# A change to a kernel

A Trainium2 kernel in raw Bass. Each change is traced through the code before it is run; then its result is given, and at the end why.

## The inputs

From the reference program:

~~~python
kernel_name = 'mk_seq_postln_d1_jaxref_r8_41e9c8'
~~~

The reference program's inputs, by name, type and shape:

~~~text
L0_attn_x: float32 [1, 2048, 128]
L0_attn_Wq: float32 [128, 128]
L0_attn_Wk: float32 [128, 128]
L0_attn_Wv: float32 [128, 128]
L0_ffn_wqkv: float32 [2, 128, 1536]
L0_ffn_q_scale: float32 [2, 64]
L0_ffn_k_scale: float32 [2, 64]
L0_ffn_wo: float32 [2, 512, 128]
L0_ffn_ln_g: float32 [2, 128]
L0_ffn_ln_b: float32 [2, 128]
L0_ffn_w1: float32 [2, 128, 682]
L0_ffn_b1: float32 [2, 682]
L0_ffn_w2: float32 [2, 341, 128]
L0_ffn_b2: float32 [2, 128]
~~~

## The kernel

This version passes the check below. Parts that the changes do not touch are left out, as marked.

~~~python
import concourse.bass as bass
from concourse import mybir
from contextlib import ExitStack
import numpy as np
P = 128
N = 2048
TILES = N // P
D = 128
DEPTH = 2
HEADS = 8
DH = 64
PAIRS = HEADS // 2
WINDOW = 64
INNER = HEADS * DH
HID = int(D * 4 * 2 / 3)
CHUNKS = [(c, min(P, HID - c)) for c in range(0, HID, P)]
GROUP = 512
GROUPS = N // GROUP
AHEAD = 5
NEG = -3.0e38
EPS = 1e-5
NORM_BANK = (1, 2, 3, 7)
NORM_PARTS = (slice(0, 14), slice(14, 16))
HALVES = ((0, 64), (64, 128))
def build(nc, x, w_qkv1, rope1, w_qkv, q_scale, k_scale, w_o, ln_g, ln_b, w_1, b_1, w_2, b_2, xpos, out):
# ... lines 26 to 32 left out
    with ctx:
        def sb(name, shape, dt=F):
            return ctx.enter_context(nc.sbuf_tensor(name, shape, dt))
        def sem(name):
            return ctx.enter_context(nc.semaphore(name))
        ident = sb("ident", [P, P])
# ... lines 39 to 51 left out
        b1 = sb("b1", [P, DEPTH, 2, len(CHUNKS)])
# ... lines 53 to 55 left out
        x0 = sb("x0", [P, N + 1])
        xa = sb("xa", [P, N + 1])
        xb = sb("xb", [P, N + 1])
        flat = scaled[:].rearrange("p a s t d -> p (a s t d)")
        x_tok = flat[:, 0:N].rearrange("p (t d) -> p t d", d=D)
# ... lines 61 to 64 left out
        rope = arena[:, 0:2 * N].rearrange("p (a n) -> p a n", a=2)
        xt, qt, kt = (arena[:, N * a:N * (a + 1)] for a in (2, 3, 4))
        v1 = arena[:, 5 * N:6 * N].rearrange("p (t d) -> p t d", d=D)
        vx = arena[0:1, 6 * N:7 * N].rearrange("p (t d) -> p t d", d=D)
        rope_tmp = arena[:, 7 * N:7 * N + 2 * GROUP].rearrange("p (a n) -> p a n", a=2)
        stats = sb("stats", [P, TILES, 6])
        mean_var = sb("mean_var", [P, TILES, 2])
        std = sb("std", [P, TILES])
        rstd = sb("rstd", [P, TILES])
        nmax = sb("nmax", [P, 2])
        bias = sb("bias", [P, 2])
# ... lines 76 to 84 left out
        pbuf = big[:, 0:2 * N].rearrange("p (u n) -> p u n", u=2)
        ptb = big[:, 2 * N:2 * N + 1024].rearrange("p (b n) -> p b n", b=2)
        ptx = big[:, 2 * N + 1024:2 * N + 1152]
# ... lines 88 to 99 left out
        eps = sb("eps", [P, 1])
        hc, rs, hn, sqf = (arena[:, N * a:N * (a + 1)] for a in range(4))
        ge, gu = big[:, 0:len(CHUNKS) * GROUP], big[:, N:N + len(CHUNKS) * GROUP]
        hn_hi, hn_lo, gu_hi, gu_lo = (nc.alloc_sbuf_tensor_at(f"{n}", [P, N], R, offset=arena_at + 4 * N * (4 + a))
                                      for a, n in enumerate(("hn_hi", "hn_lo", "gu_hi", "gu_lo")))
        fin = arena[:, 0:N]
        y_out = arena[:, N:2 * N].rearrange("p (t d) -> p t d", d=D)
        ps = ctx.enter_context(nc.psum_tensor("ps", [P, 8, 512], F))
# ... lines 108 to 114 stand in the diff
        s_vx = [sem(f"v1_rows_moved_{j}") for j in range(GROUPS)]
        s_s1, s_m1, s_b1, s_e1 = sem("scores1"), sem("max1"), sem("bias1"), sem("exp1")
        s_t1, s_pv1, s_ri1, s_o1 = sem("p1_transposed"), sem("out1"), sem("rinv1"), sem("res1")
        s_te1 = {"scalar": sem("pt1_saved_by_scalar"), "vector": sem("pt1_saved_by_vector")}
        s_bs, s_ba, s_sd, s_rd, s_ln1 = sem("bn_stats"), sem("bn_aggr"), sem("std_made"), sem("rstd_made"), sem("normed")
        s_ve, s_eps = sem("var_eps"), sem("eps_made")
        s_x0p, s_x0, s_xac = sem("x0_in_psum"), sem("x0_saved"), sem("xa_copied")
        s_hs, s_hl, s_proj, s_sq, s_qs, s_vsv, s_ks, s_ss = [sem(n) for n in (
            "hs_high_staged", "hs_low_staged", "qkv_in_psum", "squared", "q_saved", "v_saved", "k_saved", "sumsq_made")]
        s_nm, s_nq, s_nr = sem("norm_clipped"), sem("norm_rooted"), sem("norm_inverted")
        s_qn, s_tc, s_ts, s_qr = sem("qk_normed"), sem("times_cos"), sem("times_sin"), sem("qk_rotated")
        s_tt, s_kev, s_qev = sem("qk_transposed"), sem("kt_saved"), sem("qt_saved")
        s_s, s_mx, s_exp, s_inv, s_pn = [sem(n) for n in (
            "scores", "score_max", "score_exp", "exp_inv", "probs")]
        s_pt, s_pte, s_pv, s_oe, s_y, s_xb = [sem(n) for n in (
            "probs_transposed", "pt_saved", "pv_in_psum", "ot_saved", "attn_y", "xb_made")]
        s_vout = [sem("v_written_0"), sem("v_written_1")]
        s_vst = [sem("v_staged_0"), sem("v_staged_1")]
        s_cp, s_hc, s_sqf, s_vp2, s_ln, s_rs, s_hr, s_hn = [sem(n) for n in (
            "centred_in_psum", "centred_saved", "centred_squared", "var_in_psum", "var_log", "rstd_row", "hn_scaled", "hn_made")]
        s_g, s_a, s_ge, s_gu, s_y2, s_xf = [sem(n) for n in (
# ... lines 136 to 142 stand in the diff
        def tiles_in_pairs(eng, first, loop_from, loop_to, last, step):
            for t in range(first, loop_from):
                step(t, t % 2)
            with eng.Fori(loop_from // 2, loop_to // 2) as pair:
                for u in range(2):
# ... lines 148 to 153 left out
        def keys1(i):
            return min(P * (i + 1) + 1, N)
# ... lines 156 to 158 left out
        for i in range(TILES):
            lots = [list(range(k, min(k + 4, i + 1))) for k in range(0, i + 1, 4)]
            lots += [None] * (keys1(i) > P * (i + 1))
            for n, keys in enumerate(lots):
# ... lines 163 to 172 left out
        def save1(eng, copy, lot):
            _, keys, who, _ = LOTS[lot]
            eng.wait_ge(s_t1, lot + 1)
            after(eng, s_pv1, lot - 1)
            if keys is None:
                ins = copy(ptx[0:1, :], ps[0:1, 4 + lot % 2, 0:P])
            else:
                m = P * len(keys)
                ins = copy(ptb[:, lot % 2, 0:m], ps[:, 4 + lot % 2, 0:m])
            ins.then_inc(s_te1[who], 1)
# ... lines 183 to 185 left out
        def _(sp):
            for j in range(GROUPS):
                sp.dma_start(x_tok[:, 4 * j:4 * j + 4, :], x.rearrange("b (t p) d -> p (b t) d", p=P)[:, 4 * j:4 * j + 4, :]).then_inc(s_x[j], 16)
                if j == 0:
                    sp.dma_start(w1st[:], w_qkv1.rearrange("a p e -> p a e")).then_inc(s_w1st, 16)
            for j in range(GROUPS):
                part = slice(GROUP * j, GROUP * (j + 1))
                sp.dma_start(rope[:, :, part], rope1.rearrange("a p n -> p a n")[:, :, part]).then_inc(s_rope[j], 16)
# ... lines 194 to 197 left out
            for l in range(DEPTH):
# ... lines 199 to 205 left out
                for j, v in enumerate((ln_g, ln_b, b_2)):
# ... lines 207 to 214 left out
            sp.wait_ge(s_x0p, GROUPS)
            load_tables()
            for l in range(DEPTH):
# ... lines 218 to 223 left out
                def stage(t, u):
                    T = TILES * l + t
                    after(sp, s_pv, T - 1)
# ... lines 227 to 230 left out
                if l + 1 < DEPTH:
# ... lines 232 to 234 left out
                if l + 1 < DEPTH:
                    sp.wait_ge(s_qr, TILES * (l + 1))
                    load_tables()
            for j in range(GROUPS):
                sp.wait_ge(s_fo, 4 * (j + 1))
                sp.dma_start(out.rearrange("b (t p) d -> p (b t) d", p=P)[:, 4 * j:4 * j + 4, :],
                             y_out[:, 4 * j:4 * j + 4, :]).then_inc(s_out, 16)
            sp.wait_ge(s_out, 16 * GROUPS)
        @block.gpsimd
        def _(pool):
            g = nc.gpsimd
            steps = [0]
            def chain(ins):
                steps[0] += 1
                ins.then_inc(s_cchain, 1)
                pool.wait_ge(s_cchain, steps[0])
            chain(g.memset(ident[:], 0.0))
# ... lines 252 to 257 stand in the diff
            chain(g.memset(average[:], 1.0 / D))
            chain(g.tensor_scalar(centre[:], ident[:], -1.0 / D, None, ALU.add))
            for m in (mask2, mask2_first):
                chain(g.memset(m[:], 0.0))
                for a, b in HALVES:
                    for w in range(2):
                        for half in range(2):
                            own = half == w
                            v = m[a:b, :, w, half, :]
                            chain(g.affine_select(out=v, in_=v, compare_op=ALU.is_ge, fill=NEG, base=0,
                                                  pattern=[[0, 2], [-1 if own else 1, WINDOW]],
                                                  channel_multiplier=1 if own else -1))
# ... lines 270 to 278 stand in the diff
                splits[0] += 1
                pool.wait_ge(s_wsplit, splits[0])
                g.tensor_tensor(lo, w, hi.bitcast(F), ALU.subtract).then_inc(semaphore, 1)
            def split_wqkv(l):
                pool.wait_ge(s_wqkv, 16 * (l + 1))
                after(pool, s_proj, 3 * TILES * l)
                split(wqkv_hi[:], wqkv_lo[:], wqkv[:], s_wq)
            def split_w12(l):
                pool.wait_ge(s_wrest, 16 * 28)
                after(pool, s_y2, GROUPS * l)
                split(w1_hi[:], w1_lo[:], w1[:, l], s_w12)
                for c, (o, m) in enumerate(CHUNKS):
# ... lines 291 to 294 left out
            for l in range(DEPTH):
                src = xa if l else x0
                if l:
                    pool.wait_ge(s_xf, 2 * GROUPS * l)
                else:
                    pool.wait_ge(s_x0, 2 * GROUPS)
                def stage_h(t, u):
                    T = TILES * l + t
                    after(pool, s_proj, 3 * (T - 1))
                    g.tensor_copy(hs_hi[:, u, :], src[:, bass.ds(P * t, P)]).then_inc(s_hs, 1)
                tiles_in_pairs(pool, 0, 2, TILES, TILES, stage_h)
                def scale_tables(t):
                    row = bass.ds(t, 1)
                    cos, sin = (scaled[:, c, :, row, :].rearrange("p s o d -> p s (o d)") for c in range(2))
                    g.tensor_tensor(cos, cos, qkscale[:, l], ALU.mult).then_inc(s_scaled, 1)
                    for h in range(2):
                        o, i = slice(32 * h, 32 * h + 32), slice(32 * (1 - h), 32 * (1 - h) + 32)
                        g.tensor_tensor(sin[:, :, o], sin[:, :, o], qkscale[:, l, :, i], ALU.mult).then_inc(s_scaled, 1)
# ... lines 313 to 317 left out
                def front(t, T):
                    pool.wait_ge(s_scaled, 3 * T + 3)
                    pool.wait_ge(s_qn, T + 1)
                    after(pool, s_tt, 2 * T)
                    g.tensor_tensor(tc.rearrange("p (s h) d -> p s h d", s=2), qn.rearrange("p (s h) d -> p s h d", s=2),
                                    scaled[:, 0, :, bass.ds(t, 1), :].to_broadcast([P, 2, HEADS, DH]),
                                    ALU.mult).then_inc(s_tc, 1)
                def step(t, u):
# ... lines 326 to 328 left out
                    if not (isinstance(t, int) and t < 0):
                        pool.wait_ge(s_inv, T + 1)
                        after(pool, s_pt, 2 * T)
                        g.tensor_tensor(pr.rearrange("p (b k) -> p b k", b=8), sc[u].rearrange("p (b k) -> p b k", b=8),
                                        sinv[:, :, None].to_broadcast([P, 8, P]), ALU.mult).then_inc(s_pn, 1)
# ... lines 334 to 336 left out
                if l + 1 < DEPTH:
                    split_wqkv(l + 1)
                for j in range(GROUPS):
                    part = slice(GROUP * j, GROUP * (j + 1))
# ... lines 341 to 347 stand in the diff
                    part = slice(GROUP * j + h, GROUP * (j + 1) + h)
                    g.tensor_tensor(fin[a:b, GROUP * j:GROUP * (j + 1)], xa[a:b, part], x0[a:b, part],
                                    ALU.add).then_inc(s_fs, 1)
# ... lines 351 to 357 stand in the diff
                if t % 4 == 3:
                    ins.then_inc(s_xtp, 1)
            pe.wait_ge(s_w1st, 16)
            def project1(j):
                pe.wait_ge(s_xt, j + 1)
                after(pe, s_v, j)
# ... lines 364 to 368 left out
                for s in range(2):
                    after(pe, s_rsn, 2 * j + s - 1)
                    for r in range(2):
                        ins = mm(ps[:, 4 + 2 * s + r, :], w1st[:, 2 * s + r, :], xt[:, GROUP * j:GROUP * (j + 1)],
                                 start=True, stop=True)
                    ins.then_inc(s_qkp, 1)
                pe.wait_ge(s_rsn, 2 * j + 1)
                for a in range(4):
                    t = 4 * j + a
# ... lines 378 to 383 stand in the diff
                d, e = P * i, min(P * (i + 1), n)
                masked = (d // 512, (n - 1) // 512)
                for c in range(0, n, 512):
                    m = min(512, n - c)
                    mm(ps[:, c // 512, 0:m], qt[:, P * i:P * (i + 1)], kt[:, c:c + m], start=True,
                       stop=c // 512 not in masked, skip_group_check=True)
                ins = mm(ps[:, d // 512, d % 512:d % 512 + P], ident_bf[:], mask1[:, 0:P], start=False, stop=True, skip_group_check=True)
                if n > e:
                    ins = mm(ps[:, e // 512, e % 512:e % 512 + 1], ident_bf[:], mask1[:, P:P + 1], start=False, stop=True, skip_group_check=True)
                ins.then_inc(s_s1, 1)
            def transpose1(lot):
# ... lines 395 to 397 left out
                if keys is None:
                    ins = tr(ps[0:1, bank, 0:P], pbuf[:, i % 2, P * (i + 1):P * (i + 1) + 1], ident[:])
                else:
                    for a, k in enumerate(keys):
                        ins = tr(ps[:, bank, P * a:P * (a + 1)], pbuf[:, i % 2, P * k:P * (k + 1)], ident[:])
                ins.then_inc(s_t1, 1)
            def product1(lot):
                i, keys, _, _ = LOTS[lot]
                await_saved1(pe, lot)
                if keys is None:
                    pe.wait_ge(s_vx[(i + 1) // 4], 16)
                    ins = mm(ps[:, 6 + i % 2, 0:P], ptx[0:1, :], vx[0:1, i + 1, :], start=False, stop=True)
                else:
                    for a, k in enumerate(keys):
                        ins = mm(ps[:, 6 + i % 2, 0:P], ptb[:, lot % 2, P * a:P * (a + 1)], v1[:, k, :],
                                 start=k == 0, stop=lot == ends1[i] - 1 and a == len(keys) - 1)
                ins.then_inc(s_pv1, 1)
            def output1(i):
# ... lines 416 to 423 left out
                after(pe, s_o1, i - 1)
# ... lines 425 to 439 left out
            for t in range(TILES):
                pe.wait_ge(s_ln1, t + 1)
                ins = tr(ps[:, t // 4, P * (t % 4):P * (t % 4 + 1)], x_tok[:, t, :], ident[:])
                if t % 4 == 3:
                    ins.then_inc(s_x0p, 1)
            for l in range(DEPTH):
                pe.wait_ge(s_wq, l + 1)
                if l == 0:
                    pe.wait_ge(s_x0, 2 * GROUPS)
                def project(t, u):
# ... lines 450 to 454 left out
                    for a in range(3):
                        part = slice(INNER * a, INNER * (a + 1))
                        mm(ps[:, 3 * u + a, :], hs_hi[:, u, :], wqkv_hi[:, part], start=True, stop=False)
                        mm(ps[:, 3 * u + a, :], hs_hi[:, u, :], wqkv_lo[:, part], start=False, stop=False)
                        mm(ps[:, 3 * u + a, :], hs_lo[:, u, :], wqkv_hi[:, part], start=False, stop=True).then_inc(s_proj, 1)
# ... lines 460 to 462 left out
                def transposes(t, T, u):
# ... lines 464 to 466 left out
                    for s, bank in ((1, 0), (0, 1)):
                        for g in range(PAIRS):
                            c = INNER * s + P * g
                            ins = tr(ps[:, bank, P * g:P * (g + 1)], qr[:, c:c + P], ident[:])
                        ins.then_inc(s_tt, 1)
                def scores(t, T, u):
# ... lines 473 to 478 left out
                    for b in range(2):
# ... lines 480 to 485 left out
                        for g in (2 * b, 2 * b + 1):
                            for w, keys in enumerate((even, odd)):
                                c = 256 * (g % 2) + P * w
                                ins = mm(ps[:, 2 + b, c:c + P], qbd[:, g, w].rearrange("p h q -> p (h q)"), keys[:, g],
                                         start=False, stop=True, skip_group_check=True)
                        ins.then_inc(s_s, 1)
                def transpose_probs(t, T):
                    pe.wait_ge(s_pn, T + 1)
                    for b in range(2):
                        for a in range(4):
                            c = 512 * b + P * a
                            ins = tr(ps[:, 4 + b, P * a:P * (a + 1)], pr[:, c:c + P], ident[:])
                        ins.then_inc(s_pt, 1)
                def values(t, T, u):
                    pe.wait_ge(s_vst[u], staged(l, t, u))
                    after(pe, s_oe, 2 * T)
                    for b in range(2):
                        pe.wait_ge(s_pte, 2 * T + b + 1)
                        for a in range(4):
                            g, w = 2 * b + a // 2, a % 2
                            c = 512 * b + P * a
                            ins = mm(ps[:, 6 + b, P * a:P * (a + 1)], (vs if w else vm)[:, u, P * g:P * (g + 1)], pt2[:, c:c + P],
                                     start=True, stop=True)
                    ins.then_inc(s_pv, 1)
                def project_out(t, T, kept):
                    pe.wait_ge(s_kev, kept)
                    pe.wait_ge(s_oe, 2 * T + 2)
                    for g in range(PAIRS):
                        ins = mm(ps[:, 0, 0:P], wo[:, l, g, :], ot[:, g, :], start=g == 0, stop=g == PAIRS - 1)
                    ins.then_inc(s_y, 1)
                def centred(j):
                    pe.wait_ge(s_xb, 2 * (TILES * l + 4 * j + 4))
                    mm(ps[:, NORM_BANK[j], :], centre[:], xb[:, GROUP * j:GROUP * (j + 1)], start=True, stop=True).then_inc(s_cp, 1)
                def variance(j):
                    pe.wait_ge(s_sqf, GROUPS * l + j + 1)
                    mm(ps[:, NORM_BANK[j], :], average[:], sqf[:, GROUP * j:GROUP * (j + 1)], start=True, stop=True).then_inc(s_vp2, 1)
                def step(t, u):
                    T = TILES * l + t
                    exact = isinstance(t, int)
                    ahead = not (exact and t + 1 >= TILES)
                    if not (exact and not 0 <= t < TILES):
                        scores(t, T, u)
                    if not (exact and t < 2):
                        values(t - 2, T - 2, u)
                    if ahead:
                        transposes(t + 1, T + 1, 1 - u)
# ... lines 532 to 553 stand in the diff
                    return mm(o, w[1], x[0], start=False, stop=stop)
                def up(j, J):
                    part = slice(GROUP * j, GROUP * (j + 1))
                    h = (hn_hi[:, part], hn_lo[:, part])
                    pe.wait_ge(s_nlo, J + 1)
                    for c, (o, m) in enumerate(CHUNKS):
                        after(pe, s_gu, 3 * (J - 1) + c + 1)
                        for bank, f, semaphore in ((2 * c, HID + o, s_g), (2 * c + 1, o, s_a)):
                            one_pass(ps[0:m, bank, :], (w1_hi[:, f:f + m], w1_lo[:, f:f + m]), h, True, True).then_inc(semaphore, 1)
                def down(j, J):
                    after(pe, s_xf, 2 * J)
                    for c, (o, m) in enumerate(CHUNKS):
                        part = slice(GROUP * c, GROUP * (c + 1))
                        pe.wait_ge(s_glo, 3 * J + c + 1)
                        ins = one_pass(ps[:, 6, :], (w2_hi[0:m, c, :], w2_lo[0:m, c, :]), (gu_hi[0:m, part], gu_lo[0:m, part]),
# ... lines 569 to 584 stand in the diff
            for j in range(GROUPS):
                act.wait_ge(s_xtp, j + 1)
                act_fn(xt[:, GROUP * j:GROUP * (j + 1)], ps[:, j, :], ACT.Copy).then_inc(s_xt, 1)
            def save_v1(j):
                act.wait_ge(s_vp, j + 1)
                act_fn(v1[:, 4 * j:4 * j + 4, :].rearrange("p t d -> p (t d)"), ps[:, 4, :], ACT.Copy).then_inc(s_v, 1)
            for j in range(2):
                save_v1(j)
            for i in range(TILES + 1):
                if i and i % 4 == 0 and i // 4 + 1 < GROUPS:
                    save_v1(i // 4 + 1)
                if i:
                    for lot in lots_of(i - 1)[:2]:
                        save1(act, lambda o, x: act_fn(o, x, ACT.Copy), lot)
                if i < TILES:
                    act.wait_ge(s_b1, i + 1)
                    if i >= 2:
                        act.wait_ge(s_t1, ends1[i - 2])
# ... lines 603 to 610 stand in the diff
            for l in range(DEPTH):
                def project(t, u):
                    T = TILES * l + t
                    qk = qk_all[:, bass.ds(t, 1), :, :].rearrange("p o h d -> p (o h d)")
                    act.wait_ge(s_proj, 3 * T + 1)
                    after(act, s_ss, T - 1)
                    act_fn(sq[:, u, 0:INNER], ps[:, 3 * u, :], ACT.Square).then_inc(s_sq, 1)
                    act_fn(qk[:, 0:INNER], ps[:, 3 * u, :], ACT.Copy).then_inc(s_qs, 1)
                    act.wait_ge(s_proj, 3 * T + 3)
                    after(act, s_vout[u], 8 * (T - u))
                    act_fn(v_tmp[:, u, :], ps[:, 3 * u + 2, :],
                           ACT.Copy).then_inc(s_vsv, 1)
                    act.wait_ge(s_ks, T + 1)
                    act_fn(sq[:, u, INNER:2 * INNER], qk[:, INNER:2 * INNER], ACT.Square).then_inc(s_sq, 1)
                def root(n):
                    tiles = NORM_PARTS[n]
                    act.wait_ge(s_nm, 2 * l + n + 1)
                    act_fn(ssm[:, tiles], ssm[:, tiles], ACT.Sqrt).then_inc(s_nq, 1)
# ... lines 629 to 631 left out
                def transposed(t, T, u):
                    act.wait_ge(s_tt, 2 * T + 1)
                    act_fn(kring[:, :, u:u + 3:2, :], ps[:, 0, :].rearrange("p (g a k) -> p g a k", g=PAIRS, a=2),
                           ACT.Copy).then_inc(s_kev, 1)
                    act.wait_ge(s_tt, 2 * T + 2)
                    for h, (a, b) in enumerate(HALVES):
                        ins = act_fn(qbd[a:b, :, :, h, :], ps[a:b, 1, :].rearrange("p (g w q) -> p g w q", g=PAIRS, w=2), ACT.Copy)
                        if h:
                            ins.then_inc(s_qev, 1)
                def exponentials(t, T, u):
                    after(act, s_pn, T - 1)
                    after(act, s_inv, T)
                    for c in range(8):
                        if c % 4 == 0:
                            act.wait_ge(s_mx, 2 * T + c // 4 + 1)
                        act_fn(sc[u][:, P * c:P * (c + 1)], ps[:, 2 + c // 4, P * (c % 4):P * (c % 4 + 1)], ACT.Exp,
                               bias=smax[:, c:c + 1], accum_out=ssum[:, c:c + 1]).then_inc(s_exp, 1)
                def save_pt(t, T, u):
                    after(act, s_pv, T)
                    for b in range(2):
                        act.wait_ge(s_pt, 2 * T + b + 1)
                        act_fn(pt2[:, 512 * b:512 * (b + 1)], ps[:, 4 + b, :], ACT.Copy).then_inc(s_pte, 1)
                def save_centred(j):
                    act.wait_ge(s_cp, GROUPS * l + j + 1)
# ... lines 656 to 670 stand in the diff
                    if not (exact and not 0 <= t < TILES):
                        exponentials(t, T, u)
# ... lines 673 to 682 stand in the diff
                    act.wait_ge(s_hn, GROUPS * l + j + 1)
                    act_fn(hn_hi[:, part], hn[:, part], ACT.Copy).then_inc(s_nhi, 1)
                def gelu(J, c):
                    m = CHUNKS[c][1]
                    act.wait_ge(s_g, 3 * J + c + 1)
                    act_fn(ge[0:m, GROUP * c:GROUP * (c + 1)], ps[0:m, 2 * c, :], ACT.Gelu,
                           bias=b1[0:m, l, 1, c:c + 1]).then_inc(s_ge, 1)
                def gated_high(J, c):
                    m, part = CHUNKS[c][1], slice(GROUP * c, GROUP * (c + 1))
# ... lines 692 to 701 stand in the diff
                        hn_high(j + 1)
                    gelu(J, 0)
                    gelu(J, 1)
                    gated_high(J, 0)
# ... lines 706 to 713 stand in the diff
            v.memset(eps[:], EPS).then_inc(s_eps, 1)
            def rope1_chunk(j):
                part = slice(GROUP * j, GROUP * (j + 1))
                dve.wait_ge(s_rope[j], 16)
                for s, dst in enumerate((qt, kt)):
                    n = 2 * j + s
                    dve.wait_ge(s_qkp, n + 1)
                    after(dve, s_qkt, n)
                    for r in range(2):
                        v.tensor_tensor(rope_tmp[:, r, :], ps[:, 4 + 2 * s + r, :], rope[:, r, part],
                                        ALU.mult).then_inc(s_rsn if r else s_rc, 1)
                    dve.wait_ge(s_rc, n + 1)
                    dve.wait_ge(s_rsn, n + 1)
                    v.tensor_tensor(dst[:, part], rope_tmp[:, 0, :], rope_tmp[:, 1, :], ALU.add).then_inc(s_qkt, 1)
            def maximum1(i):
                dve.wait_ge(s_s1, i + 1)
                after(dve, s_e1, i - 1)
# ... lines 731 to 733 left out
                v.tensor_scalar(bias[:, i % 2:i % 2 + 1], nmax[:, i % 2:i % 2 + 1], SCALE1, None, ALU.mult).then_inc(s_b1, 1)
            def residual1(i):
                v.reciprocal(rinv[:, i % 2:i % 2 + 1], rsum[:, i % 2:i % 2 + 1]).then_inc(s_ri1, 1)
                dve.wait_ge(s_ri1, i + 1)
                dve.wait_ge(s_pv1, ends1[i])
                v.scalar_tensor_tensor(x_tok[:, i, :], ps[:, 6 + i % 2, 0:P], rinv[:, i % 2:i % 2 + 1], x_tok[:, i, :],
                                       ALU.mult, ALU.add).then_inc(s_o1, 1)
                dve.wait_ge(s_o1, i + 1)
# ... lines 742 to 753 stand in the diff
                if i < TILES:
# ... lines 755 to 772 stand in the diff
                    T = TILES * l + t
                    dve.wait_ge(s_hs, T + 1)
                    after(dve, s_proj, 3 * (T - 1))
                    v.tensor_tensor(hs_lo[:, u, :], src[:, bass.ds(P * t, P)], hs_hi[:, u, :].bitcast(F), ALU.subtract).then_inc(s_hl, 1)
                def project(t, u):
# ... lines 778 to 785 left out
                def sum_squares(t, u):
                    T = TILES * l + t
                    dve.wait_ge(s_sq, 2 * T + 2)
                    v.tensor_reduce(ss[:, bass.ds(t, 1), :].rearrange("p o h -> p (o h)"), sq[:, u, :].rearrange("p (h d) -> p h d", d=DH),
                                    AX.X, ALU.add).then_inc(s_ss, 1)
                if l:
                    dve.wait_ge(s_xf, 2 * GROUPS * l)
                else:
                    dve.wait_ge(s_x0, 2 * GROUPS)
                stage_low(0, 0)
                def clip(n):
                    tiles = NORM_PARTS[n]
                    dve.wait_ge(s_ss, TILES * l + tiles.stop)
                    v.tensor_scalar(ssm[:, tiles], ss[:, tiles], 1e-24, None, ALU.max).then_inc(s_nm, 1)
                def invert_norm(n):
                    tiles = NORM_PARTS[n]
                    dve.wait_ge(s_nq, 2 * l + n + 1)
                    v.reciprocal(rn[:, tiles], ssm[:, tiles]).then_inc(s_nr, 1)
# ... lines 804 to 809 left out
                def normalise(t, T):
                    after(dve, s_tc, T)
                    after(dve, s_ts, 2 * T)
                    v.tensor_tensor(qn, qk_all[:, bass.ds(t, 1), :, :].rearrange("p o h d -> p (o h) d"),
                                    rn[:, bass.ds(t, 1), :].rearrange("p o h -> p (o h)")[:, :, None].to_broadcast([P, 2 * HEADS, DH]),
                                    ALU.mult).then_inc(s_qn, 1)
                def times_sin(t, T):
                    dve.wait_ge(s_scaled, 3 * T + 3)
# ... lines 818 to 820 left out
                    for h in range(2):
                        o, i = slice(32 * h, 32 * h + 32), slice(32 * (1 - h), 32 * (1 - h) + 32)
                        v.tensor_tensor(th[:, :, :, o], qh[:, :, :, i],
                                        scaled[:, 1, :, bass.ds(t, 1), o].to_broadcast([P, 2, HEADS, 32]),
                                        ALU.mult).then_inc(s_ts, 1)
                def rotate(t, T):
                    dve.wait_ge(s_ts, 2 * T + 2)
                    dve.wait_ge(s_tc, T + 1)
                    v.tensor_tensor(qr, tc.rearrange("p h d -> p (h d)"), ts.rearrange("p h d -> p (h d)"), ALU.add).then_inc(s_qr, 1)
# ... lines 830 to 834 left out
                def invert_sums(t, T, u):
                    dve.wait_ge(s_exp, 8 * T + 8)
                    after(dve, s_pn, T)
                    v.reciprocal(sinv[:], ssum[:]).then_inc(s_inv, 1)
                def save_out(t, T, u):
                    dve.wait_ge(s_pv, T + 1)
                    after(dve, s_y, T)
                    for h, (a, b) in enumerate(HALVES):
                        o = ps[a:b, 6:8, :].rearrange("p b (g w h q) -> p (b g w) h q", g=2, w=2, h=2)
                        v.tensor_copy(ot[a:b].rearrange("p g (w q) -> p (g w) q", w=2), o[:, :, h, :]).then_inc(s_oe, 1)
                def residual(t, T):
                    dve.wait_ge(s_y, T + 1)
                    for h, (a, b) in enumerate(HALVES):
                        c = bass.ds(P * t + h, P)
                        v.tensor_tensor(xb[a:b, c], ps[a:b, 0, 0:P], src[a:b, c], ALU.add).then_inc(s_xb, 1)
                def step(t, u):
                    T = TILES * l + t
                    exact = isinstance(t, int)
                    ahead = not (exact and t + 2 >= TILES)
                    now = not (exact and not 0 <= t < TILES)
                    behind = not (exact and t < 2)
# ... lines 856 to 869 left out
                    if exact and t == -2:
# ... lines 871 to 874 left out
                for j in range(GROUPS):
                    J = GROUPS * l + j
                    part = slice(GROUP * j, GROUP * (j + 1))
                    dve.wait_ge(s_hc, J + 1)
                    dve.wait_ge(s_rs, J + 1)
# ... lines 880 to 894 stand in the diff
                        part = slice(GROUP * c, GROUP * (c + 1))
                        dve.wait_ge(s_ghi, 3 * J + c + 1)
                        v.tensor_tensor(gu_lo[0:m, part], gu[0:m, part], gu_hi[0:m, part].bitcast(F), ALU.subtract).then_inc(s_glo, 1)
                def residual2(j, J):
                    dve.wait_ge(s_y2, J + 1)
                    for h, (a, b) in enumerate(HALVES):
# ... lines 901 to 926 stand in the diff
    angle = np.arange(N, dtype=np.float32)[:, None] * theta[None, :]
    cos, sin = np.cos(angle).astype(np.float32), np.sin(angle).astype(np.float32)
    sign = np.where(np.arange(D) % 2 == 0, -1.0, 1.0).astype(np.float32)
    return np.ascontiguousarray(np.stack([np.repeat(cos, 2, 1).T, (np.repeat(sin, 2, 1) * sign).T]))
def xpos_constants():
# ... lines 932 to 934 left out
    t = np.arange(N, dtype=f)
    freqs = t[:, None] * inv[None, :]
    base = (half + f(0.4 * DH)) / f(1.4 * DH)
    power = (t - f(N // 2)) / f(WINDOW // 2)
    scale = np.power(base[None, :], power[:, None]).astype(f)
    both = lambda a: np.concatenate([a, a], -1).astype(f)
    cos, sin, scale = both(np.cos(freqs)), both(np.sin(freqs)), both(scale)
    sign = np.where(np.arange(DH) < DH // 2, -1.0, 1.0).astype(f)
    of_cos, of_sin = [cos * scale * f(8), cos / scale], [sin * scale * sign * f(8), sin / scale * sign]
    return np.ascontiguousarray(np.stack([np.stack(of_cos), np.stack(of_sin)]))
def kernel(L0_attn_x, L0_attn_Wq, L0_attn_Wk, L0_attn_Wv, L0_ffn_wqkv, L0_ffn_q_scale, L0_ffn_k_scale, L0_ffn_wo,
# ... lines 946 to 964 left out
    out = nc.dram_tensor("out", (1, N, D), mybir.dt.float32, kind="ExternalOutput").ap()
# ... lines 966 to 968 left out
~~~

## The check

Each version is built for the chip and then run in the instruction-level simulator with its race detector on. The run must end, and the outputs must be finite and agree with the reference within bounds. A version can fail by a data race, a semaphore race, a deadlock, NaN or inf, wrong values, a read of memory that it has not written, or a refusal by the build. The simulator fills memory that was never written with NaN and refuses most reads of bytes that still belong to an earlier tile.

## Change 1, to the kernel above

~~~diff
--- before.py
+++ after.py
@@ -108,7 +108,7 @@
         s_x, s_rope = [[sem(f"{n}_loaded_{j}") for j in range(GROUPS)] for n in ("x", "rope")]
         s_w1st, s_wqkv, s_wrest, s_tab, s_qks = [sem(n) for n in (
             "w1st_loaded", "wqkv_loaded", "wrest_loaded", "tables_loaded", "qkscale_loaded")]
-        s_const, s_cchain, s_scaled = sem("constants_made"), sem("constants_step"), sem("tables_scaled")
+        s_id, s_const, s_cchain, s_scaled = sem("ident_made"), sem("constants_made"), sem("constants_step"), sem("tables_scaled")
         s_xtp, s_xt = sem("xt_in_psum"), sem("xt_saved")
         s_qkp, s_rc, s_rsn, s_qkt = sem("qk_in_psum"), sem("rope_cos"), sem("rope_sin"), sem("qk_roped")
         s_vp, s_v = sem("v1_in_psum"), sem("v1_saved")
@@ -136,7 +136,8 @@
             "gate_in_psum", "value_in_psum", "gelu_made", "gated", "ffn_y", "ffn_out")]
         s_wsplit, s_wq, s_w12, s_nhi, s_nlo, s_ghi, s_glo = [sem(n) for n in (
             "weight_hi", "wqkv_split", "w12_split", "hn_hi_made", "hn_lo_made", "gated_hi", "gated_lo")]
-        s_fs, s_ft, s_fo, s_out = sem("final_sum"), sem("final_in_psum"), sem("final_normed"), sem("out_written")
+        s_fs, s_fs3, s_fcopy = sem("final_sum"), sem("final_sum_of_last_group"), sem("final_copied")
+        s_ft, s_fo, s_out = sem("final_in_psum"), sem("final_normed"), sem("out_written")
         def after(eng, semaphore, value):
             if not isinstance(value, int) or value > 0:
                 eng.wait_ge(semaphore, value)
@@ -252,6 +253,8 @@
             chain(g.affine_select(out=ident[:], in_=ident[:], compare_op=ALU.not_equal, fill=1.0, base=0,
                                   pattern=[[-1, P]], channel_multiplier=1))
             chain(g.tensor_copy(ident_bf[:], ident[:]))
+            g.memset(x0[0:64, N:N + 1], 0.0).then_inc(s_id, 1)
+            pool.wait_ge(s_id, 1)
             chain(g.memset(mask1[:], 0.0))
             chain(g.affine_select(out=mask1[:], in_=mask1[:], compare_op=ALU.is_ge, fill=NEG, base=1,
                                   pattern=[[-1, P + 1]], channel_multiplier=1))
@@ -270,9 +273,9 @@
             chain(g.memset(mask2_first[:, :, 0, 1, :], NEG))
             for buffer in (qbd, kring, vm):
                 chain(g.memset(buffer[:], 0.0))
-            for buffer in (x0, xa, xb):
+            for buffer in (xa, xb):
                 chain(g.memset(buffer[64:128, 0:1], 0.0))
-            g.memset(x0[0:64, N:N + 1], 0.0).then_inc(s_const, 1)
+            g.memset(x0[64:128, 0:1], 0.0).then_inc(s_const, 1)
             splits = [0]
             def split(hi, lo, w, semaphore):
                 g.tensor_copy(hi, w).then_inc(s_wsplit, 1)
@@ -341,7 +344,7 @@
                     pool.wait_ge(s_nhi, GROUPS * l + j + 1)
                     g.tensor_tensor(hn_lo[:, part], hn[:, part], hn_hi[:, part].bitcast(F), ALU.subtract).then_inc(s_nlo, 1)
             pool.wait_ge(s_nlo, GROUPS * DEPTH)
-            for j in range(GROUPS):
+            for j in range(GROUPS - 1):
                 pool.wait_ge(s_xf, 2 * (GROUPS * (DEPTH - 1) + j + 1))
                 for h, (a, b) in enumerate(HALVES):
                     after(pool, s_fs, 2 * j + h)
@@ -351,7 +354,7 @@
         @block.tensor
         def _(pe):
             mm, tr = nc.tensor.matmul, nc.tensor.transpose
-            pe.wait_ge(s_const, 1)
+            pe.wait_ge(s_id, 1)
             for t in range(TILES):
                 pe.wait_ge(s_x[t // 4], 16)
                 ins = tr(ps[:, t // 4, P * (t % 4):P * (t % 4 + 1)], x_tok[:, t, :], ident[:])
@@ -378,6 +381,8 @@
                     ins = mm(ps[:, 4, P * a:P * (a + 1)], xt[:, P * t:P * (t + 1)], w1st[:, 4, :], start=True, stop=True)
                 ins.then_inc(s_vp, 1)
             def scores1(i):
+                if i == 0:
+                    pe.wait_ge(s_const, 1)
                 pe.wait_ge(s_qkt, 2 * min(GROUPS, (i + 1) // 4 + 1))
                 after(pe, s_e1, i)
                 n = keys1(i)
@@ -532,22 +537,22 @@
                     if exact and t == TILES:
                         pe.wait_ge(s_qev, TILES * (l + 1))
                         centred(0)
-                        project_out(t - 2, T - 2, T)
-                        pe.wait_ge(s_exp, 8 * TILES * (l + 1))
-                        centred(1)
-                        centred(2)
-                        variance(0)
                     if not (exact and not 1 <= t <= TILES):
                         transpose_probs(t - 1, T - 1)
                     if exact and t == TILES:
-                        variance(1)
-                        variance(2)
-                    elif not (exact and t < 2):
+                        pe.wait_ge(s_exp, 8 * TILES * (l + 1))
+                        centred(1)
+                    if exact and t == TILES + 1:
+                        for j in range(3):
+                            variance(j)
+                    if not (exact and t < 2):
                         project_out(t - 2, T - 2, T + 2 if ahead else TILES * (l + 1))
+                    if exact and t == TILES:
+                        centred(2)
                 tiles_in_pairs(pe, -1, 2, TILES - 2, TILES + 2, step)
                 centred(3)
                 variance(3)
-                pe.wait_ge(s_ln, 2 * (l + 1) - 1)
+                pe.wait_ge(s_ln, GROUPS * (l + 1))
                 def one_pass(o, w, x, start, stop):
                     mm(o, w[0], x[0], start=start, stop=False)
                     mm(o, w[0], x[1], start=False, stop=False)
@@ -569,16 +574,26 @@
                                        c == 0, c == len(CHUNKS) - 1)
                     ins.then_inc(s_y2, 1)
                 pe.wait_ge(s_w12, 4 * (l + 1))
+                def final_transposes(j):
+                    if j == GROUPS - 1:
+                        pe.wait_ge(s_fs3, 2)
+                    else:
+                        pe.wait_ge(s_fs, 2 * (j + 1))
+                    after(pe, s_fcopy, j)
+                    for t in range(4):
+                        ins = tr(ps[:, 7, P * t:P * (t + 1)], fin[:, GROUP * j + P * t:GROUP * j + P * (t + 1)], ident[:])
+                    ins.then_inc(s_ft, 1)
                 for j in range(GROUPS + 1):
                     if j < GROUPS:
                         up(j, GROUPS * l + j)
+                    if l == DEPTH - 1 and j == GROUPS:
+                        final_transposes(2)
                     if j:
                         down(j - 1, GROUPS * l + j - 1)
-            for t in range(TILES):
-                pe.wait_ge(s_fs, 2 * (t // 4 + 1))
-                ins = tr(ps[:, t // 4, P * (t % 4):P * (t % 4 + 1)], fin[:, P * t:P * (t + 1)], ident[:])
-                if t % 4 == 3:
-                    ins.then_inc(s_ft, 1)
+                    if l == DEPTH - 1 and 2 <= j < GROUPS:
+                        final_transposes(j - 2)
+                if l == DEPTH - 1:
+                    final_transposes(3)
         @block.scalar
         def _(act):
             act_fn = nc.scalar.activation
@@ -603,8 +618,9 @@
                         act.wait_ge(s_ri1, i - 1)
                     act_fn(pbuf[:, i % 2, 0:keys1(i)], ps[:, 0:4, :].rearrange("p b n -> p (b n)")[:, 0:keys1(i)], ACT.Exp,
                            bias=bias[:, i % 2:i % 2 + 1], scale=SCALE1, accum_out=rsum[:, i % 2:i % 2 + 1]).then_inc(s_e1, 1)
-            act.wait_ge(s_ve, 1)
-            act_fn(std[:], std[:], ACT.Sqrt).then_inc(s_sd, 1)
+            for n, tiles in enumerate((slice(0, 12), slice(12, 16))):
+                act.wait_ge(s_ve, n + 1)
+                act_fn(std[:, tiles], std[:, tiles], ACT.Sqrt).then_inc(s_sd, 1)
             for j in range(GROUPS):
                 act.wait_ge(s_x0p, j + 1)
                 act_fn(x0[0:64, GROUP * j:GROUP * (j + 1)], ps[0:64, j, :], ACT.Copy).then_inc(s_x0, 1)
@@ -656,15 +672,10 @@
                     centred = ps[:, NORM_BANK[j], :]
                     act_fn(hc[:, GROUP * j:GROUP * (j + 1)], centred, ACT.Copy).then_inc(s_hc, 1)
                     act_fn(sqf[:, GROUP * j:GROUP * (j + 1)], centred, ACT.Square).then_inc(s_sqf, 1)
-                def inverse_std2(a, b):
+                def variance_logs(a, b):
                     act.wait_ge(s_vp2, GROUPS * l + b)
                     for j in range(a, b):
-                        ins = act_fn(rs[:, GROUP * j:GROUP * (j + 1)], ps[:, NORM_BANK[j], :], ACT.Ln, bias=eps[:, 0:1])
-                    ins.then_inc(s_ln, 1)
-                    act.wait_ge(s_ln, 2 * l + (a > 0) + 1)
-                    for j in range(a, b):
-                        part = slice(GROUP * j, GROUP * (j + 1))
-                        act_fn(rs[:, part], rs[:, part], ACT.Exp, scale=-0.5).then_inc(s_rs, 1)
+                        act_fn(rs[:, GROUP * j:GROUP * (j + 1)], ps[:, NORM_BANK[j], :], ACT.Ln, bias=eps[:, 0:1]).then_inc(s_ln, 1)
                 def step(t, u):
                     T = TILES * l + t
                     exact = isinstance(t, int)
@@ -673,10 +684,12 @@
                     if not (exact and t + 1 >= TILES):
                         transposed(t + 1, T + 1, 1 - u)
                     if exact and t == TILES:
-                        for j in range(3):
-                            save_centred(j)
+                        save_centred(0)
                     if not (exact and t < 1):
                         save_pt(t - 1, T - 1, 1 - u)
+                    if exact and t == TILES:
+                        save_centred(1)
+                        save_centred(2)
                 tiles_in_pairs(act, -1, 2, TILES - 2, TILES + 1, step)
                 def hn_high(j):
                     part = slice(GROUP * j, GROUP * (j + 1))
@@ -692,10 +705,17 @@
                     act.wait_ge(s_gu, 3 * J + c + 1)
                     after(act, s_y2, J)
                     act_fn(gu_hi[0:m, part], gu[0:m, part], ACT.Copy).then_inc(s_ghi, 1)
-                inverse_std2(0, 3)
+                def final_copy(j):
+                    act.wait_ge(s_ft, j + 1)
+                    act_fn(y_out[:, 4 * j:4 * j + 4, :].rearrange("p t d -> p (t d)"), ps[:, 7, :], ACT.Copy).then_inc(s_fcopy, 1)
+                variance_logs(0, 3)
+                save_centred(3)
+                variance_logs(3, 4)
+                for j in range(GROUPS):
+                    part = slice(GROUP * j, GROUP * (j + 1))
+                    act.wait_ge(s_ln, GROUPS * l + j + 1)
+                    act_fn(rs[:, part], rs[:, part], ACT.Exp, scale=-0.5).then_inc(s_rs, 1)
                 hn_high(0)
-                save_centred(3)
-                inverse_std2(3, 4)
                 for j in range(GROUPS):
                     J = GROUPS * l + j
                     if j + 1 < GROUPS:
@@ -706,8 +726,14 @@
                     gelu(J, 2)
                     gated_high(J, 1)
                     gated_high(J, 2)
-            act.wait_ge(s_ve, 2)
-            act_fn(std[:], std[:], ACT.Sqrt).then_inc(s_sd, 1)
+                    if l == DEPTH - 1 and j >= 2:
+                        final_copy(j - 2)
+                if l == DEPTH - 1:
+                    final_copy(2)
+                    act.wait_ge(s_ve, 3)
+                    act_fn(std[:, 0:12], std[:, 0:12], ACT.Sqrt).then_inc(s_sd, 1)
+            act.wait_ge(s_ve, 4)
+            act_fn(std[:, 12:16], std[:, 12:16], ACT.Sqrt).then_inc(s_sd, 1)
         @block.vector
         def _(dve):
             v = nc.vector
@@ -742,12 +768,22 @@
                 v.bn_stats(stats[:, i, :], x_tok[:, i, :]).then_inc(s_bs, 1)
                 dve.wait_ge(s_bs, i + 1)
                 v.bn_aggr(mean_var[:, i, :], stats[:, i, :]).then_inc(s_ba, 1)
-            def inverse_std(n):
-                dve.wait_ge(s_ba, TILES * n)
-                v.tensor_scalar(std[:], mean_var[:, :, 1], EPS, None, ALU.add).then_inc(s_ve, 1)
-                dve.wait_ge(s_sd, n)
-                v.reciprocal(rstd[:], std[:]).then_inc(s_rd, 1)
-                dve.wait_ge(s_rd, n)
+            def inverse_std(n, tiles):
+                var_eps(n, tiles)
+                invert_std(n, tiles)
+            def var_eps(n, tiles):
+                dve.wait_ge(s_ba, TILES * (n // 2) + tiles.stop)
+                v.tensor_scalar(std[:, tiles], mean_var[:, tiles, 1], EPS, None, ALU.add).then_inc(s_ve, 1)
+            def invert_std(n, tiles):
+                dve.wait_ge(s_sd, n + 1)
+                v.reciprocal(rstd[:, tiles], std[:, tiles]).then_inc(s_rd, 1)
+                dve.wait_ge(s_rd, n + 1)
+            def normalise1(t):
+                v.tensor_scalar(x_tok[:, t, :], x_tok[:, t, :], mean_var[:, t, 0:1], rstd[:, t:t + 1],
+                                ALU.subtract, ALU.mult).then_inc(s_ln1, 1)
+            def save_x0(j):
+                dve.wait_ge(s_x0p, j + 1)
+                v.tensor_copy(x0[64:128, GROUP * j + 1:GROUP * (j + 1) + 1], ps[64:128, j, :]).then_inc(s_x0, 1)
             for j in range(2):
                 rope1_chunk(j)
             for i in range(TILES + 1):
@@ -755,18 +791,41 @@
                     maximum1(i)
                 if i and i % 4 == 0 and i // 4 + 1 < GROUPS:
                     rope1_chunk(i // 4 + 1)
+                if i == TILES:
+                    var_eps(0, slice(0, 12))
                 if i:
                     for lot in lots_of(i - 1)[2:]:
                         save1(dve, v.tensor_copy, lot)
+                if i == TILES:
+                    invert_std(0, slice(0, 12))
+                    for t in range(4):
+                        normalise1(t)
+                if i:
                     dve.wait_ge(s_e1, i)
                     residual1(i - 1)
-            inverse_std(1)
-            for t in range(TILES):
-                v.tensor_scalar(x_tok[:, t, :], x_tok[:, t, :], mean_var[:, t, 0:1], rstd[:, t:t + 1],
-                                ALU.subtract, ALU.mult).then_inc(s_ln1, 1)
+            var_eps(1, slice(12, 16))
+            for t in range(4, 12):
+                normalise1(t)
+            invert_std(1, slice(12, 16))
+            for t in range(12, 16):
+                normalise1(t)
             for j in range(GROUPS):
-                dve.wait_ge(s_x0p, j + 1)
-                v.tensor_copy(x0[64:128, GROUP * j + 1:GROUP * (j + 1) + 1], ps[64:128, j, :]).then_inc(s_x0, 1)
+                save_x0(j)
+            def final_tile(t):
+                return ps[:, 7, P * (t % 4):P * (t % 4 + 1)] if t >= 12 else y_out[:, t, :]
+            def final_stats(j):
+                if j == 3:
+                    dve.wait_ge(s_ft, j + 1)
+                else:
+                    dve.wait_ge(s_fcopy, j + 1)
+                for t in range(4 * j, 4 * j + 4):
+                    v.bn_stats(stats[:, t, :], final_tile(t)).then_inc(s_bs, 1)
+                for t in range(4 * j, 4 * j + 4):
+                    dve.wait_ge(s_bs, TILES + t + 1)
+                    v.bn_aggr(mean_var[:, t, :], stats[:, t, :]).then_inc(s_ba, 1)
+            def final_norm(t):
+                v.tensor_scalar(y_out[:, t, :], final_tile(t), mean_var[:, t, 0:1], rstd[:, t:t + 1],
+                                ALU.subtract, ALU.mult).then_inc(s_fo, 1)
             for l in range(DEPTH):
                 src = xa if l else x0
                 def stage_low(t, u):
@@ -880,15 +939,14 @@
                     v.tensor_tensor(hn[:, part], hc[:, part], rs[:, part], ALU.mult).then_inc(s_hr, 1)
                     dve.wait_ge(s_hr, J + 1)
                     v.tensor_scalar(hn[:, part], hn[:, part], cols[:, l, 0:1], cols[:, l, 1:2], ALU.mult, ALU.add).then_inc(s_hn, 1)
-                def gate(J):
-                    for c, (o, m) in enumerate(CHUNKS):
-                        part = slice(GROUP * c, GROUP * (c + 1))
-                        dve.wait_ge(s_a, 3 * J + c + 1)
-                        dve.wait_ge(s_ge, 3 * J + c + 1)
-                        after(dve, s_ghi, 3 * (J - 1) + c + 1)
-                        after(dve, s_glo, 3 * (J - 1) + c + 1)
-                        v.scalar_tensor_tensor(gu[0:m, part], ps[0:m, 2 * c + 1, :], b1[0:m, l, 0, c:c + 1],
-                                               ge[0:m, part], ALU.add, ALU.mult).then_inc(s_gu, 1)
+                def gate(J, c):
+                    m, part = CHUNKS[c][1], slice(GROUP * c, GROUP * (c + 1))
+                    dve.wait_ge(s_a, 3 * J + c + 1)
+                    dve.wait_ge(s_ge, 3 * J + c + 1)
+                    after(dve, s_ghi, 3 * (J - 1) + c + 1)
+                    after(dve, s_glo, 3 * (J - 1) + c + 1)
+                    v.scalar_tensor_tensor(gu[0:m, part], ps[0:m, 2 * c + 1, :], b1[0:m, l, 0, c:c + 1],
+                                           ge[0:m, part], ALU.add, ALU.mult).then_inc(s_gu, 1)
                 def gated_low(J):
                     after(dve, s_y2, J)
                     for c, (o, m) in enumerate(CHUNKS):
@@ -901,26 +959,33 @@
                         part = slice(GROUP * j + h, GROUP * (j + 1) + h)
                         v.scalar_tensor_tensor(xa[a:b, part], ps[a:b, 6, :], cols[a:b, l, 2:3], xb[a:b, part],
                                                ALU.add, ALU.add).then_inc(s_xf, 1)
-                for j in range(GROUPS + 1):
+                for j in range(GROUPS):
                     J = GROUPS * l + j
-                    if j < GROUPS:
-                        gate(J)
-                    if j == GROUPS - 1:
-                        gated_low(J)
+                    gate(J, 0)
+                    gate(J, 1)
+                    if j < GROUPS - 1:
+                        gate(J, 2)
                     if j:
                         residual2(j - 1, J - 1)
-                    if j < GROUPS - 1:
-                        gated_low(J)
-            tile = lambda t: ps[:, t // 4, P * (t % 4):P * (t % 4 + 1)]
-            for t in range(TILES):
-                dve.wait_ge(s_ft, t // 4 + 1)
-                v.bn_stats(stats[:, t, :], tile(t)).then_inc(s_bs, 1)
-                dve.wait_ge(s_bs, TILES + t + 1)
-                v.bn_aggr(mean_var[:, t, :], stats[:, t, :]).then_inc(s_ba, 1)
-            inverse_std(2)
-            for t in range(TILES):
-                v.tensor_scalar(y_out[:, t, :], tile(t), mean_var[:, t, 0:1], rstd[:, t:t + 1],
-                                ALU.subtract, ALU.mult).then_inc(s_fo, 1)
+                    if j == GROUPS - 1:
+                        gate(J, 2)
+                    gated_low(J)
+                    if l == DEPTH - 1 and j >= 2:
+                        final_stats(j - 2)
+                if l == DEPTH - 1:
+                    final_stats(2)
+                    inverse_std(2, slice(0, 12))
+                    for t in range(12):
+                        final_norm(t)
+                residual2(GROUPS - 1, GROUPS * (l + 1) - 1)
+            dve.wait_ge(s_xf, 2 * GROUPS * DEPTH)
+            for h, (a, b) in enumerate(HALVES):
+                part = slice(GROUP * 3 + h, GROUP * 4 + h)
+                v.tensor_tensor(fin[a:b, GROUP * 3:GROUP * 4], xa[a:b, part], x0[a:b, part], ALU.add).then_inc(s_fs3, 1)
+            final_stats(3)
+            inverse_std(3, slice(12, 16))
+            for t in range(12, 16):
+                final_norm(t)
 def rope_constants():
     i = np.arange(D // 2, dtype=np.float32)
     theta = np.power(np.float32(10000.0), (np.float32(-2.0) * i / np.float32(D)).astype(np.float32)).astype(np.float32)
~~~

### Trace

1. Hunks in order.
- 108, 136: new semaphores `s_id`, `s_fs3`, `s_fcopy`.
- 252, 270: the `x0[0:64, N]` memset moves up and raises `s_id`; the `x0[64:128, 0]` memset raises `s_const`.
- 341: pool sums `fin` groups 0..2 only.
- 351, 378: PE starts on `s_id`; `s_const` is awaited in `scores1(0)`.
- 532: `centred`, `variance`, `project_out` reordered (banks 0..3); `s_ln` target 4(l+1).
- 569: `final_transposes` into bank 7.
- 603: first Sqrt split into 0:12 and 12:16.
- 656 to 692: `s_ln` per group, `save_centred` moved, `final_copy` of bank 7 into `y_out`.
- 706: two final Sqrts.
- 742, 755: first norm split; `final_*` helpers.
- 880, 901: per-chunk `gate`, DVE sums `fin` group 3, final norm.

2. Constants. Is `ident` complete at `s_id`? `chain` waits after the `affine_select` and the `ident_bf` copy, and the memset raising `s_id` is issued after those waits. The printed `project1` uses only `w1st` and `xt`. `mask1` is first read in `scores1(0)`, behind `pe.wait_ge(s_const, 1)`. `x0[64:128, 0]` is read by `stage_h` and `stage_low` after `s_x0` 8, downstream of that wait. The allocations of `qbd`, `kring`, `vm` and the call order of `project1` are left out. Three added semaphores give about 109, against the 256 on the core that the Trainium skill, "Trainium Kernel Development and Optimization", states, of which some are reserved.

3. First norm, deadlock question. At i=16, `var_eps(0)` waits `s_ba` 12 (15 issued) and gives `s_ve` 1. ACT reaches that wait after saving `lots_of(15)[:2]`; those need only `s_t1` and `s_pv1` of earlier lots. DVE saves lots [2:], waits `s_sd` 1, then `s_rd` 1, and normalises tiles 0..3. After `residual1(15)`, `var_eps(1)` waits 16·0+16 = 16, giving `s_ve` 2 and then `s_sd` 2. `s_ln1` counts 1..16 in tile order, and no wait points backwards.

4. Early `s_ln1`. PE writes banks 0..3 on `s_ln1`, and `normalise1(0..3)` now precedes `dve.wait_ge(s_e1, 16)`. Can Exp(15) still read `ps[:, 0:4]`? DVE's `save1` waits `s_t1` for tile 15's lots, which transpose `pbuf`, the output of that Exp. The wait that puts `transpose1` behind that Exp is in left-out lines 416 to 423. Banks 1..3 also need `s_ln1` ≥ 5, issued after the printed `s_e1` 16 wait. `residual1(15)` reads bank 7, away from bank 0. `load_tables` overwrites `x_tok` after `s_x0p` 4, which follows `s_ln1` 16.

5. Attention tail, l=0. At t=16 PE runs `values(14)`, `centred(0)` (bank 1, after `s_qev` 16), `transpose_probs(15)`, `centred(1)` (bank 2, after `s_exp` 128), `project_out(14, kept=16)` and `centred(2)` (bank 3, `s_xb` 24). That `s_exp` wait also covers bank 3. `kept` equals the old value T=16. ACT runs `save_centred(0)`, `save_pt(15)`, `save_centred(1)`, `save_centred(2)`, matching PE's producer order. At t=17 `values(15)` needs `s_pte` 32, given before ACT waits `s_cp` 2. `variance(0..2)` wait `s_sqf` 1..3 before rewriting their banks. `centred(3)` writes bank 7 after `s_xb` 32, which follows `s_y` 16 and so `s_oe` 32.

6. `s_ln` counts. There are four increments per layer, all on ACT. Exp waits 4l+j+1 before rewriting `rs` group j in place. PE waits 4 and 8, so every Ln read of banks 1, 2, 3 and 7 ends before `up` and before `final_transposes(0)`. `variance_logs(3, 4)` waits `s_vp2` 4l+4, which needs `s_sqf` from `save_centred(3)`, issued just before it.

7. Feed-forward order on DVE. For j<3 the order gate, `residual2`, `gated_low` is unchanged. At j=3, l=1 it is `gate(7,0)`, `gate(7,1)`, `residual2(2)` (`s_y2` 7, `s_xf` 14), `gate(7,2)`, `gated_low(7)`. `down(3)` needs `s_xf` 14 and `s_glo` 22..24, all produced by then. For l=0 the trailing `residual2(3, 3)` brings `s_xf` to 8, the value the next layer awaits.

8. Final pipeline, l=1, deadlock question.
- `final_transposes(0)` follows `down(1)` and waits `s_fs` 2. Pool needs `s_nlo` 8 and `s_xf` 10. `hn_high(3)` opens ACT's j=2, reached after `gated_high(5,·)` with `s_y2` 5 from `down(0)`. `s_xf` 10 comes at DVE's j=1.
- `final_transposes(1)` needs `s_fs` 4 (`s_xf` 12, DVE j=2) and `s_fcopy` 1 (ACT end of j=2, needing `s_y2` 6 and `s_ft` 1).
- `final_transposes(2)` precedes `down(3)`. It needs `s_fs` 6 (`s_xf` 14) and `s_fcopy` 2, which follows `gated_high(7,2)`, needing `s_gu` 24 and `s_y2` 7. None of these depends on `down(3)`.
- `final_stats(0..2)` wait `s_fcopy` 1, 2, 3, and `gated_low` precedes them in each trip.
- `inverse_std(2)` waits `s_ba` 28, gives `s_ve` 3 and receives `s_sd` 3.
- `residual2(3)` gives `s_xf` 16, then `s_fs3` 2, `s_ft` 4, `s_ba` 32, `s_ve` 4, `s_sd` 4 and `s_fo` 16.
Every chain terminates.

9. Bank 7. The Trainium skill, "PSUM — Partial Sum Buffer", warns that any two engines on one bank and quadrant collide. PE's group j waits `after(pe, s_fcopy, j)`, ACT's copy waits `s_ft` j+1, and DVE reads the bank only after `s_ft` 4, itself behind `s_fcopy` 3. No write follows. `down` and `residual2` stay in bank 6.

10. Aliases. `y_out` shares bytes with `rs`, and `fin` with `hc`. `final_copy(j)` writes `rs` group j while the layer still runs. Are DVE's reads of `rs` finished? The chain is `s_ft` ← `s_fs` ← `pool.wait_ge(s_nlo, 8)` ← `s_nhi` 8 ← `s_hn` 8 ← `s_hr` 8. DVE's own writes to `fin[:, 1536:2048]` and `y_out` tiles 12..15 follow its `s_hr` 8 wait. The new sum reads `xa` columns 1536+h..2047+h after `s_xf` 16, and `x0` after `s_x0` 8. Both inputs start at partition a, as the Trainium skill, "VectorE: DVE Perf Modes", requires.

11. Same-engine hazards. `bn_aggr` for tile t waits `s_bs` 17+t. `final_norm` rewrites `y_out` in place after those waits and after `s_rd`. Sqrt and reciprocal of different parts touch disjoint columns of `std`, and each reciprocal waits for its own part's Sqrt on `s_sd`. The output DMA of group j waits `s_fo` 4(j+1), counted in tile order by DVE alone. Each instruction has at most one fp32 PSUM input, on ACT or DVE.

12. Weighing. No step reached a fault, and the counts of `s_ln`, `s_ve`, `s_sd`, `s_ba`, `s_fs`, `s_ft` and `s_fo` agree. The riskiest new access is `final_copy` writing `y_out` over `rs` from the reused bank 7, closed by `pool.wait_ge(s_nlo, GROUPS * DEPTH)` and `after(pe, s_fcopy, j)`. The residual doubt is a race around the earlier PE start or bank 0, where lines are left out. The forecast is a pass.

Verdict before the run: it passes the check (chance of passing: 85 in 100).

### Result

The version failed with a data race.

~~~text
RaceCondition: Serialization hazard (Pool instruction with Q7 core 0 writing SBUF partitions 64-79 then Pool instruction with Q7 core 4 writing SBUF partitions 64-79): the earlier instruction is Pool instruction #38 and engine Pool is only synchronized with Pool instructions through #37 when the current instruction issues; two Q7 cores both reading, or both writing, the same 16 SBUF partitions at the same time can corrupt data and hang the Pool engine (seen on trn2 hardware). Make the Pool engine wait for the earlier instruction's completion before it issues the current one.
Earlier instruction:
I-387 :  PL Memset wait:S[constants_step]>=31 out=[dt.float32@x0_set+131136:[[2049, 64], [1, 1]]] mode=Const constant=0  update:S[constants_made]++1
Current instruction:
I-389 :  PL TensorCopy wait:S[wqkv_loaded]>=16 out=[dt.float32r@wqkv_hi_set:[[1536, 128], [1, 1536]]] in=[dt.float32@wqkv_set:[[1536, 128], [1, 1536]]]  update:S[weight_hi]++1
~~~

## Trying a fix

The message pairs the Pool memset that raises `constants_made` (#38, issued behind `constants_step` 31) with the next TensorCopy, `wqkv` into `wqkv_hi`, which waits only for `wqkv_loaded` 16. Pool is synchronized through #37 alone. Q7 cores are counted from an operand's start partition: in `g.memset(x0[64:128, 0:1], 0.0)` core 0 writes partitions 64-79, while in the 128-partition copy core 4 does. `split_wqkv(0)` waits for the weights, and its `after` on `s_proj` adds no wait for l=0. The change set this off by making this memset the unchained last one; formerly that was `x0[0:64, N:N + 1]`, whose core split matches the copy's. A repair can make Pool wait for the memset's completion. Waiting on `s_const` directly after it covers whatever Pool instruction follows and keeps the early `s_id`. The other printed half-height Pool writes are already followed by a wait or are last: the `s_id` memset, `chain`, and the `s_fs` sums.

~~~diff
--- before.py
+++ after.py
@@ -277,4 +277,5 @@
                 chain(g.memset(buffer[64:128, 0:1], 0.0))
             g.memset(x0[64:128, 0:1], 0.0).then_inc(s_const, 1)
+            pool.wait_ge(s_const, 1)
             splits = [0]
             def split(hi, lo, w, semaphore):
~~~

`pool.wait_ge(s_const, 1)` holds the weight split until the memset has completed, so cores 0 and 4 cannot meet on partitions 64-79. The memset needs nothing issued later, so no deadlock arises, and the count stays 1 for `scores1(0)`. The risk is a second fault that this early stop hid, in the first norm, the reordered attention tail or the final pipeline over bank 7. The printed counts there agree, so a pass is likely. Chance of passing: 87 in 100.

The patched version passed the check.

The run confirms that the added wait clears the race and that no second fault was hidden behind it in the check; the patched version was not run on a chip. The patch cures the fault with one real wait and gives up only the overlap of the one-column memset with the next Pool instruction. The call of `split_wqkv(0)` is in left-out lines; its place after the memset is read from the message. Chaining that memset ahead of another fully awaited one would mend it too.

## Why change 1 failed

The deciding rule comes from the message: two Q7 cores may not both write, or both read, the same 16 partitions unsynchronized, even in different tensors. The Trainium skill, "GPSIMD Engine Reference", agrees that consecutive Pool instructions are no barrier between cores. Before the change, the `x0[64:128, 0:1]` memset was inside `chain`, and the unchained one started at partition 0 like the copy. The failing version was not run on a chip either.

The trace in hindsight. Step 2 visited the line but followed only its readers: "`x0[64:128, 0]` is read by `stage_h` and `stage_low` after `s_x0` 8". It did not ask what Pool issues next. Step 11, "Same-engine hazards", covered DVE and ACT and skipped Pool.

The printed diff showed the sign: the memset on partitions 64:128 left `chain` with no wait on Pool after it, while the moved `x0[0:64, N:N + 1]` memset did get `pool.wait_ge(s_id, 1)`. The call of `split_wqkv(0)` is left out, but the layer loop prints only `split_wqkv(l + 1)`, and the definition waits on `s_wqkv` alone for l=0. Step 12 put its residual doubt on the PE start and bank 0. The patched version passed with both as the change left them, so neither was the fault.

To carry over. When a change takes a Pool instruction out of its completion chain or alters its start partition, look at the Pool instructions that follow it, up to the wait that covers its completion, even if they touch other tensors. If one of them overlaps it in partitions, both reading or both writing them, but starts at a different one, so that another Q7 core serves the shared partitions, check that Pool waits for the first to complete between them, on its semaphore, on one that follows from it, or by an explicit drain.
